# A change to a kernel

A Trainium2 kernel in raw Bass. Each change is traced through the code before it is run; then its result is given, and at the end why.

## The inputs

From the reference program:

~~~python
kernel_name = 'mk_cond_seq_d4_seqx_r8_1e5165'
~~~

The reference program's inputs, by name, type and shape:

~~~text
x: float32 [2, 512, 144]
cond_1152: float32 [2, 144]
L0_cond_w_adaln: float32 [144, 864]
L0_cond_b_adaln: float32 [864]
L0_cond_w_qkv: float32 [144, 432]
L0_cond_b_qkv: float32 [432]
L0_cond_w_proj: float32 [144, 144]
L0_cond_b_proj: float32 [144]
L0_cond_w_gate: float32 [144, 4]
L0_cond_w1: float32 [4, 144, 576]
L0_cond_b1: float32 [4, 576]
L0_cond_w2: float32 [4, 576, 144]
L0_cond_b2: float32 [4, 144]
L1_cond_w_mod: float32 [144, 864]
L1_cond_b_mod: float32 [864]
L1_cond_w_qkv: float32 [144, 432]
L1_cond_b_qkv: float32 [432]
L1_cond_g_q: float32 [9]
L1_cond_g_k: float32 [9]
L1_cond_w_proj: float32 [144, 144]
L1_cond_b_proj: float32 [144]
L1_cond_w1: float32 [144, 576]
L1_cond_b1: float32 [576]
L1_cond_w2: float32 [576, 144]
L1_cond_b2: float32 [144]
L2_cond_W_qkv: float32 [144, 432]
L2_cond_b_qkv: float32 [432]
L2_cond_W_proj: float32 [144, 144]
L2_cond_b_proj: float32 [144]
L2_cond_W_fc1: float32 [144, 576]
L2_cond_b_fc1: float32 [576]
L2_cond_W_fc2: float32 [576, 144]
L2_cond_b_fc2: float32 [144]
L2_cond_W_ada: float32 [144, 864]
L2_cond_b_ada: float32 [864]
L3_cond_P: float32 [144, 64]
L3_cond_W: float32 [2016, 144]
L3_cond_b: float32 [2016]
~~~

## The kernel

This version passes the check below. Parts that the changes do not touch are left out, as marked.

~~~python
from contextlib import ExitStack
import concourse.bass as bass
from concourse import mybir
F32 = mybir.dt.float32
F32R = mybir.dt.float32r
I32 = mybir.dt.int32
ALU = mybir.AluOpType
ACT = mybir.ActivationFunctionType
AX = mybir.AxisListType
RMAX = bass.bass_isa.ReduceOp.max
P = 128
B, N, C = 2, 512, 144
NH, HD = 16, 9
T = N // P
CR = C - P
LAYERS, EXPERTS, TOP_K = 3, 4, 2
FF = 4 * C
FT = FF // P
FR = FF - FT * P
DW = 96
EPS = 1e-6
GRP = 4
G = NH // GRP
S_BANKS, M_BANKS, D_BANKS = 2, 3, 2
PROBS = 8
MAXROW = 3 * HD
VW = HD + 1
BLOCKS = LAYERS * B
STEPS = T * NH
GSTEPS = T * GRP
# ... lines 31 to 33 left out
NM = W2T_AT + C
NMD = N1 + C
NL = 3 * C + C
GATE_AT = NL
NLG = NL + EXPERTS
S = 64
NSKEW = S * (S - 1) // 2
VP = 126
VT = NSKEW // VP
TAYLOR = 12
WCH = 2
SQUARINGS = 16
MLPS = EXPERTS * B + (LAYERS - 1) * B
ITEMS = MLPS + LAYERS
def mlps_of(block):
    layer, b = divmod(block, B)
    return range(EXPERTS * b, EXPERTS * b + EXPERTS) if layer == 0 else [EXPERTS * B + block - B]
def mlp_item(m):
    return 1 + m if m < 2 else m + 2 if m <= EXPERTS * B else m + 3
LAYER_ITEM = [0, 3, EXPERTS * B + 3]
def stages(block):
    out = []
    if block == 0:
        out += [("prep", 1), ("norm", 1, "msa"), ("qkv", 1), ("prep", 2), ("mods", 1, 0), ("prep", 3)]
    if block >= 1:
        out += after_attention(block - 1)
    if block == 1:
        out += [("mods", 1, 1)]
    if block == 2:
        out += [("mods", 2, 0), ("prep", LAYER_ITEM[2])]
    if block == 3:
        out += [("mods", 2, 1)]
    if 1 <= block < BLOCKS - 1:
        out += [("norm", block + 1, "msa"), ("qkv", block + 1)]
    if block == BLOCKS - 1:
        out += [("norm", block - 1, "x"), ("rotate", 0)]
    return out
def after_attention(block):
    out = [("norm", block, "o"), ("proj", block), ("norm", block, "mlp")]
    if block // B == 0:
        out.append(("gate", block))
    for m in mlps_of(block):
        out.append(("mlp", m, block))
    return out
HEAD = [("mods", 0, 0), ("mods", 0, 1), ("prep", 0), ("norm", 0, "msa"), ("qkv", 0)]
TAIL = after_attention(BLOCKS - 1) + [("norm", BLOCKS - 1, "x"), ("rotate", 1)]
WOVEN = [st for block in range(BLOCKS) for st in stages(block)]
BANKS_OF = {"prep": (), "mods": (2,), "norm": (0, 2, 0), "qkv": (2, 2, 2, 2, 2, 2), "proj": (2,), "gate": (1, 0),
            "mlp": (5, 1, 1), "rotate": (2,)}
def due(n):
    block, step = divmod(n, STEPS)
    total = sum(len(BANKS_OF[s[0]]) for s in stages(block))
    first, last = (0 if block == 0 else 4), (STEPS if block == BLOCKS - 1 else STEPS - GSTEPS - 2)
    upto = lambda u: total * max(0, min(u - first, last - first)) // (last - first)
    return upto(step + 1) - upto(step)
QR_CHAIN = [("v", t) for t in range(VT)] + [("v_rows",), ("p_load",)]
QR_CHAIN += [("mgs", j) for j in range(S)] + [("unit_cols",)]
QR_CHAIN += [("lu", j) for j in range(S)] + [("signs",), ("less_one",), ("y",), ("m", 0), ("m", 1)]
EXP_CHAIN = [("skew",), ("scale",)] + [("taylor", n) for n in range(TAYLOR - 1, 0, -1)] + [("turned",)]
EXP_CHAIN += [("square", i) for i in range(SQUARINGS)]
EXP_FROM = 141
def solver_plan():
    plan = [[] for _ in range(BLOCKS * STEPS)]
    for i, part in enumerate(QR_CHAIN):
        plan[2 * i].append(part)
    for i, part in enumerate(EXP_CHAIN):
        plan[EXP_FROM + 4 * i].append(part)
    last = {part: n for n, parts in enumerate(plan) for part in parts}
    assert last[EXP_CHAIN[-1]] < last[("less_one",)] and last[QR_CHAIN[-1]] < BLOCKS * STEPS - GSTEPS
    return plan
SOLVER_PLAN = solver_plan()
SOLVER_BANK = ("v_rows", "p_load", "mgs", "lu", "skew", "taylor", "turned", "square", "y", "m")
MAX_SHARE = [2, 2] + [1] * (GSTEPS - 4) + [0, 0]
TURN_AT = GSTEPS - 2
def max_tiles(step):
    at = sum(MAX_SHARE[:step % GSTEPS])
    return [divmod(i, GRP) for i in range(at, at + MAX_SHARE[step % GSTEPS])]
class Banks:
    def __init__(self, banks, drained):
        self.banks, self.drained, self.n = banks, drained, 0
    def take(self):
        before, i = divmod(self.n, len(self.banks))
        self.n += 1
        return self.banks[i], self.drained[i], before
def idle(ring, stage):
    for n in BANKS_OF[stage]:
        for _ in range(n):
            ring.take()
        yield
class Tally:
    def __init__(self):
        self.n = {}
    def next(self, name):
        self.n[name] = self.n.get(name, 0) + 1
        return self.n[name]
def build(nc, a, out):
    with ExitStack() as ctx:
        def sb(name, shape, dt=F32):
            return ctx.enter_context(nc.sbuf_tensor(name, shape, dt))
        def bank(name):
            return ctx.enter_context(nc.psum_tensor(name, [P, 512], F32))
        def sem(name):
            return ctx.enter_context(nc.semaphore(name))
# ... lines 137 to 142 left out
        h_tok = sb("h_tok", [P, T, P + DW])
# ... lines 144 to 164 left out
        qkv_tok = sb("qkv_tok", [P, T, 3 * C])
# ... lines 166 to 170 left out
        qs_tok = sb("qs_tok", [P, NH, 32], F32R)
        ks_tok = sb("ks_tok", [P, NH, 32], F32R)
        q_t = sb("q_t", [P, 2, G, N], F32R)
        k_t = sb("k_t", [P, 2, G, N], F32R)
        v_aug = sb("v_aug", [P, 2, T, NH * VW + 32])
# ... lines 176 to 223 left out
        v_scratch = nc.dram_tensor("v_scratch", [B * VT, VP], F32, kind="Internal").ap()
# ... lines 225 to 232 left out
        gain_in = sem("gain_in")
        ada_in = sem("ada_in")
        item_in = sem("item_in")
        p_in = sem("p_in")
        w_in = [sem(f"w_in{i}") for i in range(2)]
        scratch_in = sem("scratch_in")
        skew_in = sem("skew_in")
        y_stored = [sem(f"y_stored{i}") for i in range(2)]
        names = ("zeroed ident_ready consts_ready weights_ready c_exp c_wide mods_part mods_full xn_ready "
                 "h_tok_ready h_turned h_hi_ready qkv_full qk_normed stack_ready stack_turned scores_full probs_ready "
                 "pv_done o_copied o_turned o_taken max_full max_turned max_placed proj_full "
                 "gate_full gate_shifted gate_exp up_full g_raw_ready g_lo_ready down_full y_ready "
                 "dve_done pool_done solver_full col_done v_summed "
                 "norm_in norm_out rot_ready").split()
        s = {n: sem(n) for n in names}
        def ring_m():
            return Banks(m_banks, m_drained)
        def ring_d():
            return Banks(d_banks, d_drained)
# ... lines 252 to 301 left out
            def load_item(i):
                if i == 0:
                    sp.wait_ge(s["zeroed"], 1)
                else:
                    sp.wait_ge(s["weights_ready"], i)
                for dst, src in item_dmas[i]:
                    sp.dma_start(dst, src).then_inc(item_in, 16)
            def load_ada(l):
                if l:
                    sp.wait_ge(s["mods_part"], 4 * l)
                w, b = [("L0_cond_w_adaln", "L0_cond_b_adaln"), ("L1_cond_w_mod", "L1_cond_b_mod"),
                        ("L2_cond_W_ada", "L2_cond_b_ada")][l]
                sp.dma_start(ada_a[:, :], a[w][0:P, :]).then_inc(ada_in, 16)
                sp.dma_start(ada_d[0:CR, :], a[w][P:C, :]).then_inc(ada_in, 16)
                sp.dma_start(ada_d[CR:CR + 1, :], a[b].rearrange("(o n) -> o n", o=1)).then_inc(ada_in, 16)
            def load_w(i):
                if i >= 2:
                    sp.wait_ge(s["v_summed"], WCH * (i - 1))
                sp.dma_start(w_rows[:, i % 2, :, :],
                             a["L3_cond_W"].rearrange("(t p) c -> p t c", p=VP)[:, WCH * i:WCH * (i + 1), :])\
                    .then_inc(w_in[i % 2], 16)
# ... lines 323 to 371 left out
        def _(pool):
            ring, mring, seen = ring_d(), ring_m(), Tally()
            done = [0]
            def link(ins):
                done[0] += 1
                ins.then_inc(s["pool_done"], 1)
                pool.wait_ge(s["pool_done"], done[0])
            pool.memset(raw_d[:, :], 0.0).then_inc(s["zeroed"], 1)
            link(pool.memset(ident[:, :], 0.0))
            pool.affine_select(out=ident[:, :], in_=ident[:, :], compare_op=ALU.not_equal, fill=1.0, base=0,
                               pattern=[[-1, P]], channel_multiplier=1).then_inc(s["ident_ready"], 1)
            link(pool.memset(h_tok[:, :, :], 0.0))
            for at in (C, P + 64 + CR):
# ... lines 385 to 398 left out
            for i in range(SQUARINGS):
                pool.memset(pow2[:, i:i + 1], float(2 ** i)).then_inc(s["pool_done"], 1)
            done[0] += SQUARINGS
            pool.memset(skew[:, :, :], 0.0).then_inc(s["consts_ready"], 1)
            def prep(i):
                if i in LAYER_ITEM:
                    l = LAYER_ITEM.index(i)
# ... lines 406 to 418 left out
                pool.tensor_tensor(lo[:, 0:na], raw_a[:, 0:na], hi[:, 0:na].bitcast(F32), ALU.subtract)\
                    .then_inc(s["pool_done"], 1)
                done[0] += 1
                for to, frm, n in cuts:
# ... lines 423 to 429 left out
                pool.wait_ge(s["weights_ready"], i + 1)
            def norm(blk, kind):
                b, l = blk % B, blk // B
                mv = mod[:, b, l % 2, :, :]
                first = 0 if kind == "msa" else 3
                if kind == "o":
                    pool.wait_ge(s["o_taken"], G * (blk + 1))
                    if seen.n.get("norm", 0):
                        pool.wait_ge(s["h_turned"], T * seen.n["norm"])
                seen.next("norm")
                for t in range(T):
                    if kind != "o":
                        pool.wait_ge(s["xn_ready"], seen.next("xn_ready"))
                    tile = h_tok[:, t, 0:C]
                    d2 = h_tok[:, t, P + 32:P + DW].rearrange("p (r w) -> p r w", r=2)[:, :, 0:CR]
                    src = h_tok[:, t, P:C]
                    if kind in ("msa", "mlp"):
                        link(pool.tensor_tensor(tile, tile, mv[:, first + 1, :], ALU.mult))
                        link(pool.tensor_tensor(tile, tile, mv[:, first, :], ALU.add))
                    elif kind == "o":
                        link(pool.tensor_copy(tile, o_tok[:, blk % 2, t, :]))
                    pool.tensor_copy(d2, src.unsqueeze(1).to_broadcast([P, 2, CR]))\
                        .then_inc(s["h_tok_ready"], 1)
                yield
                ring.take(), ring.take()
                yield
                yield
            def qkv(blk):
                l, i2 = blk // B, blk % 2
                def split(t):
                    tile = qkv_tok[:, t, :]
                    heads = lambda at: tile[:, at:at + C].rearrange("p (h d) -> p h d", d=HD)
                    places = lambda to: to[:, :, 0:3 * HD].rearrange("p h (w d) -> p h w d", w=3)
                    if l == 1:
                        pool.wait_ge(s["qk_normed"], seen.next("qk_normed"))
                    else:
                        pool.wait_ge(*copied[t])
                    if seen.n.get("stack", 0):
                        pool.wait_ge(s["stack_turned"], 2 * seen.n["stack"])
                    seen.next("stack")
                    for to, at, w in ((qs_tok, 0, slice(0, 2)), (ks_tok, C, slice(0, 3, 2))):
                        link(pool.tensor_copy(places(to)[:, :, w, :],
                                              heads(at).unsqueeze(2).to_broadcast([P, NH, 2, HD])))
                    pool.tensor_tensor(qs_tok[:, :, 2 * HD:3 * HD], heads(0), qs_tok[:, :, 0:HD].bitcast(F32),
                                       ALU.subtract).then_inc(s["pool_done"], 1)
                    pool.tensor_tensor(ks_tok[:, :, HD:2 * HD], heads(C), ks_tok[:, :, 0:HD].bitcast(F32),
                                       ALU.subtract).then_inc(s["pool_done"], 1)
                    done[0] += 2
                    pool.tensor_copy(v_aug[:, i2, t, 0:NH * VW].rearrange("p (h w) -> p h w", w=VW)[:, :, 0:HD],
                                     heads(2 * C)).then_inc(s["stack_ready"], 1)
                copied = {}
                for slot in range(2 + T):
                    for i in range(2):
                        _, drained, before = ring.take()
                        if slot < 2:
                            copied[2 * slot + i] = (drained, before + 1)
                    if slot >= 2:
                        split(slot - 2)
                    yield
            def mlp(m, blk):
                for slot, banks in enumerate(BANKS_OF["mlp"]):
                    for _ in range(banks):
                        ring.take()
                    if slot == 0 and 1 <= m < MLPS - 1:
                        prep(mlp_item(m + 1))
                    yield
            def solver(step):
                if step[0] in SOLVER_BANK:
                    mring.take()
                if step[0] == "scale":
                    pool.wait_ge(s["norm_in"], 1)
                    pool.partition_all_reduce(rs_norm[:, 1, :], rs_norm[:, 0, :], S, RMAX).then_inc(s["norm_out"], 1)
            walk = {"norm": norm, "qkv": qkv, "mlp": mlp}
            def side(todo):
                for st in todo:
                    if st[0] == "prep":
                        prep(*st[1:])
                    else:
                        yield from walk[st[0]](*st[1:]) if st[0] in walk else idle(ring, st[0])
# ... lines 509 to 519 left out
        def _(act):
            ring, mring, seen = ring_d(), ring_m(), Tally()
            act.wait_ge(c_in, 48)
            act.activation(e_a[:, :], c_a[:, :], ACT.Exp, scale=-1.0).then_inc(s["c_exp"], 1)
            act.activation(e_d[:, :], c_d[:, :], ACT.Exp, scale=-1.0).then_inc(s["c_exp"], 1)
            act.activation(e_row, c_row[:, :, :], ACT.Exp, scale=-1.0).then_inc(s["c_exp"], 1)
            def exps(n):
                if n >= PROBS and n % GRP == 0:
                    act.wait_ge(s["pv_done"], (n - PROBS) // GRP + 1)
                act.wait_ge(s["scores_full"], n + 1)
                act.activation(probs[:, n % PROBS, :], s_banks[n % S_BANKS][:, :], ACT.Exp, scale=HD ** -0.5)\
                    .then_inc(s["probs_ready"], 1)
            def o_copy(grp):
                act.wait_ge(s["pv_done"], T * (grp + 1))
                act.activation(o_t[:, :], o_bank[:, :], ACT.Copy).then_inc(s["o_copied"], 1)
            def norm(blk, kind):
                yield
                (a_bank, _, _), (d_bank, _, _) = ring.take(), ring.take()
                yield
                act.wait_ge(s["h_turned"], T * seen.next("norm"))
                act.activation(h_hi[:, :], a_bank[:, :], ACT.Copy).then_inc(s["h_hi_ready"], 1)
                act.activation(h_d[:, :], d_bank[0:DW, :], ACT.Copy).then_inc(s["h_hi_ready"], 1)
                yield
            def qkv(blk):
                for slot in range(2 + T):
                    taken = ring.take(), ring.take()
                    if slot < 2:
                        for i, (bk, drained, _) in enumerate(taken):
                            act.wait_ge(s["qkv_full"], seen.next("qkv_full"))
                            act.activation(qkv_tok[:, 2 * slot + i, :], bk[:, 0:3 * C], ACT.Copy).then_inc(drained, 1)
                    else:
                        bk, drained, _ = taken[0]
                        act.wait_ge(s["stack_turned"], seen.next("stack_turned"))
                        seen.next("stack_turned")
                        act.activation(q_t[:, blk % 2, :, (slot - 2) * P:(slot - 1) * P],
                                       bk[:, :].rearrange("p (g n) -> p g n", g=G), ACT.Copy).then_inc(drained, 1)
                    yield
            def gate(blk):
                ring.take()
                yield
                act.wait_ge(s["gate_shifted"], seen.next("gate_shifted"))
                act.activation(cw[:, :, :], logits[:, :, :], ACT.Exp).then_inc(s["gate_exp"], 1)
                yield
            def mlp(m, blk):
                for f in range(FT + 1):
                    bk, drained, _ = ring.take()
                    n = seen.next("up_full")
                    act.wait_ge(s["up_full"], n)
                    if n > 2:
                        act.wait_ge(s["g_lo_ready"], n - 2)
                    act.activation(g_raw[:, (n - 1) % 2, :], bk[:, :], ACT.Gelu_apprx_tanh)\
                        .then_inc(s["g_raw_ready"], 1)
                    act.activation(g_hi[:, f, :], bk[:, :], ACT.Gelu_apprx_tanh).then_inc(drained, 1)
                yield
                for pair in range(2):
                    ring.take()
                    yield
            def solver(step):
                if step[0] in SOLVER_BANK:
                    bk, drained, before = mring.take()
                    full = seen.next("solver_full")
                if step[0] == "v_rows":
                    act.wait_ge(drained, before + 1)
                    act.dma_start(v_scratch, v_row[:, :]).then_inc(scratch_in, 16)
                elif step[0] == "p_load":
                    act.wait_ge(s["solver_full"], full)
                    act.activation(q_rows[:, :], bk[0:S, 0:C], ACT.Copy).then_inc(drained, 1)
            walk = {"norm": norm, "qkv": qkv, "gate": gate, "mlp": mlp}
            def side(todo):
                for st in todo:
                    yield from walk[st[0]](*st[1:]) if st[0] in walk else idle(ring, st[0])
# ... lines 591 to 614 left out
        def _(dve):
            ring, mring, seen = ring_d(), ring_m(), Tally()
            done = [0]
            def link(ins):
                done[0] += 1
                ins.then_inc(s["dve_done"], 1)
                dve.wait_ge(s["dve_done"], done[0])
            def rsqrt(y, v, t):
                link(dve.tensor_scalar(y.bitcast(I32), v.bitcast(I32), -0.5, 1597463007.0, ALU.mult, ALU.add))
                for _ in range(3):
                    link(dve.scalar_tensor_tensor(out=t, in0=v, scalar=-0.5, in1=y, op0=ALU.mult, op1=ALU.mult))
                    link(dve.tensor_tensor(t, t, y, ALU.mult))
                    link(dve.scalar_tensor_tensor(out=y, in0=t, scalar=1.5, in1=y, op0=ALU.add, op1=ALU.mult))
# ... lines 628 to 639 left out
            def take_max(grp, t, j):
                bk, drained, _ = mring.take()
                dve.wait_ge(s["max_full"], seen.next("max_full"))
                dve.tensor_reduce(row_max[:, grp % 2, t, MAXROW + 32 * j:MAXROW + 32 * j + 1], bk[:, :], AX.X, ALU.max).then_inc(drained, 1)
            def place_max(grp):
                bk, drained, before = mring.take()
                q = q_t[:, grp // G % 2, grp % G, :]
                dve.wait_ge(s["max_turned"], grp + 1)
                dve.scalar_tensor_tensor(out=q, in0=bk[:, :], scalar=-1.0, in1=q.bitcast(F32), op0=ALU.mult,
                                         op1=ALU.add).then_inc(drained, 1)
                dve.wait_ge(drained, before + 1)
            def o_normalise(grp):
                dve.wait_ge(s["o_turned"], grp + 1)
                view = o_bank[:, :].rearrange("p (t j w) -> p t j w", t=T, j=GRP)
                link(dve.reciprocal(o_rden[:, :, :], view[:, :, :, HD]))
                g = grp % G
                dst = o_tok[:, grp // G % 2, :, g * GRP * HD:(g + 1) * GRP * HD].rearrange("p t (j d) -> p t j d", d=HD)
                dve.tensor_tensor(dst, view[:, :, :, 0:HD], o_rden[:, :, :].unsqueeze(3).to_broadcast([P, T, GRP, HD]),
                                  ALU.mult).then_inc(s["o_taken"], 1)
            def mods(l, b):
                for half in range(2):
                    bk, drained, before = ring.take()
                    dve.wait_ge(s["mods_full"], seen.next("mods_full"))
                    src = bk[:, 0:3 * C].rearrange("p (v c) -> p v c", v=3)
                    dst = mod[:, b, l % 2, 3 * half:3 * half + 3, :]
                    dve.tensor_copy(dst[:, 0:3:2, :], src[:, 0:3:2, :]).then_inc(s["mods_part"], 1)
                    dve.tensor_scalar(dst[:, 1, :], src[:, 1, :], 1.0, None, ALU.add).then_inc(drained, 1)
                    dve.wait_ge(drained, before + 1)
                    dve.wait_ge(s["mods_part"], seen.next("mods_part"))
                yield
            def norm(blk, kind):
                b = blk % B
                if kind != "o":
                    if kind == "msa" and blk < B:
                        dve.wait_ge(x_in[b], 16)
                    if kind != "x":
                        for i in range(T):
                            dve.bn_stats(stat[:, i, :], x_tok[:, b * T + i, :]).then_inc(s["dve_done"], 1)
                        done[0] += T
                        dve.wait_ge(s["dve_done"], done[0])
                        for i in range(T):
                            dve.bn_aggr(mean_var[:, i, :], stat[:, i, :]).then_inc(s["dve_done"], 1)
                        done[0] += T
                        dve.wait_ge(s["dve_done"], done[0])
                        link(dve.tensor_scalar(nwt[:, 1, 0:T], mean_var[:, :, 1], EPS, None, ALU.add))
                        rsqrt(rstd[:, :], nwt[:, 1, 0:T], nwt[:, 0, 0:T])
                    if seen.n.get("norm", 0):
                        dve.wait_ge(s["h_turned"], T * seen.n["norm"])
                    for t in range(T):
                        tile = x_tok[:, b * T + t, :]
                        if kind == "x":
                            ins = dve.tensor_copy(h_tok[:, t, 0:C], tile)
                        else:
                            ins = dve.tensor_scalar(h_tok[:, t, 0:C], tile, mean_var[:, t, 0:1], rstd[:, t:t + 1],
                                                    ALU.subtract, ALU.mult)
                        ins.then_inc(s["xn_ready"], 1)
                seen.next("norm")
                yield
                (a_bank, a_free, _), (d_bank, d_free, _) = ring.take(), ring.take()
                yield
                dve.wait_ge(s["h_hi_ready"], 2 * seen.n["norm"])
                dve.tensor_tensor(h_lo[:, :], a_bank[:, :], h_hi[:, :].bitcast(F32), ALU.subtract)\
                    .then_inc(a_free, 1)
                dve.tensor_tensor(h_d[32:64, :], d_bank[32:64, :], h_d[32:64, :].bitcast(F32), ALU.subtract)\
                    .then_inc(d_free, 1)
                yield
            def qkv(blk):
                l, copied = blk // B, []
                for slot in range(2 + T):
                    taken = ring.take(), ring.take()
                    if slot < 2:
                        copied += [(drained, before + 1) for _, drained, before in taken]
                    if slot < T and l == 1:
                        t = slot
                        if blk == B and t == 0:
                            dve.wait_ge(gain_in, 32)
                        dve.wait_ge(*copied[t])
                        qk = qkv_tok[:, t, 0:2 * C].rearrange("p (h d) -> p h d", d=HD)
                        wide = lambda v: v.unsqueeze(2).to_broadcast([P, 2 * NH, HD])
                        link(dve.tensor_reduce(qk_mean[:, :], qk, AX.X, ALU.add))
                        link(dve.tensor_scalar(qk_mean[:, :], qk_mean[:, :], 1.0 / HD, None, ALU.mult))
                        link(dve.tensor_tensor(qk, qk, wide(qk_mean[:, :]), ALU.subtract))
                        link(dve.tensor_tensor(qk_sq[:, :, :], qk, qk, ALU.mult))
                        link(dve.tensor_reduce(qk_var[:, :], qk_sq[:, :, :], AX.X, ALU.add))
                        link(dve.tensor_scalar(qk_var[:, :], qk_var[:, :], 1.0 / HD, EPS, ALU.mult, ALU.add))
                        rsqrt(qk_rstd[:, :], qk_var[:, :], nwt[:, 0, :])
                        link(dve.tensor_tensor(qk, qk, wide(qk_rstd[:, :]), ALU.mult))
                        g4 = qkv_tok[:, t, 0:2 * C].rearrange("p (w h d) -> p w h d", w=2, d=HD)
                        dve.tensor_tensor(g4, g4, qk_gain[:, :, :].unsqueeze(2).to_broadcast([P, 2, NH, HD]),
                                          ALU.mult).then_inc(s["qk_normed"], 1)
                        dve.wait_ge(s["qk_normed"], seen.next("qk_normed"))
                    if slot >= 2:
                        bk, drained, _ = taken[1]
                        seen.next("stack_turned")
                        dve.wait_ge(s["stack_turned"], seen.next("stack_turned"))
                        dve.tensor_copy(k_t[:, blk % 2, :, (slot - 2) * P:(slot - 1) * P],
                                        bk[:, :].rearrange("p (g n) -> p g n", g=G)).then_inc(drained, 1)
                    yield
            def residual(bk, drained, before, blk, t0, vector):
                b, l = blk % B, blk // B
                gv = mod[:, b, l % 2, vector, :].unsqueeze(1).to_broadcast([P, 2, C])
                dve.tensor_tensor(gated[:, :, :], bk[:, 0:2 * C].rearrange("p (t c) -> p t c", t=2), gv, ALU.mult)\
                    .then_inc(drained, 1)
                dve.wait_ge(drained, before + 1)
                xs = x_tok[:, b * T + t0:b * T + t0 + 2, :]
                link(dve.tensor_tensor(xs, xs, gated[:, :, :], ALU.add))
            def proj(blk):
                for pair in range(2):
                    bk, drained, before = ring.take()
                    dve.wait_ge(s["proj_full"], seen.next("proj_full"))
                    residual(bk, drained, before, blk, 2 * pair, 2)
                yield
            def gate(blk):
                bk, drained, before = ring.take()
                dve.wait_ge(s["gate_full"], seen.next("gate_full"))
                dve.tensor_copy(logits[:, :, :], bk[:, 0:T * EXPERTS].rearrange("p (t e) -> p t e", t=T))\
                    .then_inc(drained, 1)
                dve.wait_ge(drained, before + 1)
                e4 = [P, T, EXPERTS, EXPERTS]
                for i, op in ((0, ALU.is_gt), (1, ALU.is_equal)):
                    for t in range(T):
                        link(dve.tensor_tensor(g_cmp[:, i, EXPERTS * t:EXPERTS * t + EXPERTS, :],
                                               logits[:, t, :].unsqueeze(1).to_broadcast([P, EXPERTS, EXPERTS]),
                                               logits[:, t, :].unsqueeze(2).to_broadcast([P, EXPERTS, EXPERTS]), op))
                eq = g_cmp[:, 1, :, :].rearrange("p (t e) j -> p t e j", t=T)
                link(dve.tensor_tensor(eq, eq, lower[:, :, :].unsqueeze(1).to_broadcast(e4), ALU.mult))
                link(dve.tensor_tensor(g_cmp[:, 0, :, :], g_cmp[:, 0, :, :], g_cmp[:, 1, :, :], ALU.add))
                link(dve.tensor_reduce(g_rank[:, :, :].rearrange("p t e -> p (t e)"), g_cmp[:, 0, :, :], AX.X, ALU.add))
                link(dve.tensor_scalar(g_rank[:, :, :], g_rank[:, :, :], TOP_K - 0.5, None, ALU.is_lt))
                link(dve.tensor_reduce(g_sum[:, :], logits[:, :, :], AX.X, ALU.max))
                dve.tensor_tensor(logits[:, :, :], logits[:, :, :],
                                  g_sum[:, :].unsqueeze(2).to_broadcast([P, T, EXPERTS]), ALU.subtract)\
                    .then_inc(s["gate_shifted"], 1)
                yield
                dve.wait_ge(s["gate_exp"], seen.next("gate_exp"))
                link(dve.tensor_tensor(cw[:, :, :], cw[:, :, :], g_rank[:, :, :], ALU.mult))
                link(dve.tensor_reduce(g_sum[:, :], cw[:, :, :], AX.X, ALU.add))
                link(dve.reciprocal(g_sum[:, :], g_sum[:, :]))
                link(dve.tensor_tensor(cw[:, :, :], cw[:, :, :],
                                       g_sum[:, :].unsqueeze(2).to_broadcast([P, T, EXPERTS]), ALU.mult))
                yield
            def mlp(m, blk):
                for f in range(FT + 1):
                    _, drained, before = ring.take()
                    n = seen.next("g_raw_ready")
                    dve.wait_ge(drained, before + 1)
                    if f < FT:
                        dve.tensor_tensor(g_lo[:, f, :], g_raw[:, (n - 1) % 2, :], g_hi[:, f, :].bitcast(F32),
                                          ALU.subtract).then_inc(s["g_lo_ready"], 1)
                    else:
                        dve.tensor_tensor(g_hi[FR:P, f, :], g_raw[FR:P, (n - 1) % 2, :],
                                          g_hi[FR:P, f, :].bitcast(F32), ALU.subtract)\
                            .then_inc(s["g_lo_ready"], 1)
                yield
                for pair in range(2):
                    bk, drained, before = ring.take()
                    dve.wait_ge(s["down_full"], seen.next("down_full"))
                    if blk // B == 0:
                        e = m % EXPERTS
                        for i in range(2):
                            t = 2 * pair + i
                            src, w = bk[:, i * C:(i + 1) * C], cw[:, t, e:e + 1]
                            if e == 0:
                                ins = dve.tensor_scalar(moe[:, t, :], src, w, None, ALU.mult)
                            else:
                                ins = dve.scalar_tensor_tensor(out=moe[:, t, :], in0=src, scalar=w,
                                                               in1=moe[:, t, :], op0=ALU.mult, op1=ALU.add)
                            if i == 0:
                                link(ins)
                        ins.then_inc(drained, 1)
                        dve.wait_ge(drained, before + 1)
                    else:
                        residual(bk, drained, before, blk, 2 * pair, 5)
                    if blk // B == 0 and e == EXPERTS - 1 and pair == 1:
                        b, l = blk % B, blk // B
                        gv = mod[:, b, l % 2, 5, :].unsqueeze(1).to_broadcast([P, T, C])
                        link(dve.tensor_tensor(moe[:, :, :], moe[:, :, :], gv, ALU.mult))
                        xs = x_tok[:, b * T:(b + 1) * T, :]
                        link(dve.tensor_tensor(xs, xs, moe[:, :, :], ALU.add))
                    yield
# ... lines 820 to 836 left out
            def solver(step, meanwhile):
# ... lines 838 to 841 left out
                def drain(ins):
                    ins.then_inc(drained, 1)
                    dve.wait_ge(drained, before + 1)
# ... lines 845 to 860 left out
                elif kind == "mgs":
# ... lines 862 to 872 left out
                    meanwhile()
                    dve.wait_ge(s["dve_done"], done[0])
                    link(dve.reciprocal(s_small[:, 1:2], s_small[:, 3:4]))
                    link(dve.tensor_scalar(s_small[:, 2:3], s_small[:, 0:1], s_small[:, 1:2], neg_after[:, j:j + 1],
# ... lines 877 to 886 left out
                elif kind == "lu":
# ... lines 888 to 894 left out
                    meanwhile()
                    dve.wait_ge(s["dve_done"], done[0])
                    link(dve.reciprocal(s_small[:, 1:2], s_small[:, 0:1]))
                    link(dve.tensor_scalar(s_small[:, 2:3], lu[:, j:j + 1], s_small[:, 1:2], neg_after[:, j:j + 1],
# ... lines 899 to 961 left out
                    link(dve.tensor_tensor(m_lo[:, b, :], bk[:, 0:C], m_hi[:, b, :].bitcast(F32), ALU.subtract))
                    link(dve.tensor_copy(m_d[:, b, :], bk[0:DW, 256:256 + C]))
                    drain(dve.tensor_tensor(m_d[64:DW, b, :], bk[64:DW, 256:256 + C],
                                            m_d[64:DW, b, :].bitcast(F32), ALU.subtract))
            walk = {"mods": mods, "norm": norm, "qkv": qkv, "proj": proj, "gate": gate, "mlp": mlp,
                    "rotate": rotate}
            def side(todo):
                for st in todo:
                    yield from walk[st[0]](*st[1:]) if st[0] in walk else idle(ring, st[0])
            dve.wait_ge(s["consts_ready"], 1)
            for _ in side(HEAD):
                pass
            for t in range(T):
                for j in range(GRP):
                    take_max(0, t, j)
            place_max(0)
            woven = side(WOVEN)
            for n in range(BLOCKS * STEPS + 1):
                grp = n // GSTEPS
                if n % GSTEPS == 5 and grp > 0:
                    o_normalise(grp - 1)
                maxima = list(max_tiles(n)) if grp + 1 < BLOCKS * G else []
                def next_max():
                    if maxima:
                        take_max(grp + 1, *maxima.pop(0))
# ... lines 987 to 1000 left out
        def _(pe):
# ... lines 1002 to 1005 left out
            def take(r):
                bk, drained, before = r.take()
                if before:
                    pe.wait_ge(drained, before)
                return bk, (drained, before + 1)
            def linear(dst, h, w_hi, w_lo, w_d):
                h1, h2, hd = h
                pe.matmul(dst, h1, w_hi, start=True, stop=False)
                pe.matmul(dst, h2, w_hi, start=False, stop=False)
                pe.matmul(dst, h1, w_lo, start=False, stop=False)
                return pe.matmul(dst, hd, w_d, start=False, stop=True)
            def h_tile(t):
                cols = slice(t * P, (t + 1) * P)
                return h_hi[:, cols], h_lo[:, cols], h_d[:, cols]
            def scores(n):
                grp, kt, j = n // GSTEPS, n % GSTEPS // GRP, n % GRP
                par, g = grp // G % 2, grp % G
                rows = slice(32 * j, 32 * j + 32)
                if n % GSTEPS == 0:
                    pe.wait_ge(*placed[grp])
                if n >= S_BANKS:
                    pe.wait_ge(s["probs_ready"], n - S_BANKS + 1)
                pe.matmul(s_banks[n % S_BANKS][:, :], k_t[rows, par, g, kt * P:(kt + 1) * P], q_t[rows, par, g, :],
                          start=True, stop=True).then_inc(s["scores_full"], 1)
            def max_scores(grp, t, j):
                par, g = grp // G % 2, grp % G
                rows = slice(32 * j, 32 * j + 32)
                if grp % G == 0 and t == 0 and j == 0:
                    for w in stacks[grp // G]:
                        pe.wait_ge(*w)
                bk, _ = take(mring)
                pe.matmul(bk[:, :], q_t[rows, par, g, t * P:(t + 1) * P], k_t[rows, par, g, :],
                          start=True, stop=True).then_inc(s["max_full"], 1)
            def max_turn(grp):
                for i in range(M_BANKS):
                    pe.wait_ge(m_drained[i], (mring.n + M_BANKS - 1 - i) // M_BANKS)
                bk, placed[grp] = take(mring)
                for t in range(T):
                    ins = pe.transpose(bk[:, t * P:(t + 1) * P], row_max[:, grp % 2, t, :], ident[:, :])
                ins.then_inc(s["max_turned"], 1)
            def pv(quad):
                grp, kt = quad // T, quad % T
                par, g = grp // G % 2, grp % G
                pe.wait_ge(s["probs_ready"], GRP * (quad + 1))
                if kt == 0 and grp > 0:
                    pe.wait_ge(s["o_taken"], grp)
                for j in range(GRP):
                    at = (g * GRP + j) * VW
                    ins = pe.matmul(o_bank[32 * j:32 * j + 32, :], v_aug[:, par, kt, at:at + 32],
                                    probs[:, (GRP * quad + j) % PROBS, :],
                                    start=(kt == 0), stop=(kt == T - 1), skip_group_check=True)
                ins.then_inc(s["pv_done"], 1)
            def o_turn(grp):
                pe.wait_ge(s["o_copied"], grp + 1)
                for t in range(T):
                    ins = pe.transpose(o_bank[:, t * P:(t + 1) * P], o_t[:, t * P:(t + 1) * P], ident[:, :])
                ins.then_inc(s["o_turned"], 1)
            def mods(l, b):
                for half in range(2):
                    bk, _ = take(ring)
                    pe.wait_ge(ada_in, 48 * (l + 1))
                    pe.wait_ge(s["c_wide"], 2)
                    cols = slice(3 * C * half, 3 * C * (half + 1))
                    pe.matmul(bk[:, 0:3 * C], c_wide_a[:, b, :], ada_a[:, cols], start=True, stop=False)
                    pe.matmul(bk[:, 0:3 * C], c_wide_d[:, b, :], ada_d[:, cols], start=False, stop=True)\
                        .then_inc(s["mods_full"], 1)
                yield
            def norm(blk, kind):
                yield
                (a_bank, a_done), (d_bank, d_done) = take(ring), take(ring)
                for t in range(T):
                    n = seen.next("h_tok_ready")
                    pe.wait_ge(s["h_tok_ready"], n)
                    cols = slice(t * P, (t + 1) * P)
                    pe.transpose(a_bank[:, cols], h_tok[:, t, 0:P], ident[:, :])
                    pe.transpose(d_bank[0:DW, cols], h_tok[:, t, P:P + DW], ident[:, :]).then_inc(s["h_turned"], 1)
                    if t == 1:
                        yield
                h_ready[:] = [a_done, d_done]
                yield
            def h_wait():
                for w in h_ready:
                    pe.wait_ge(*w)
            def qkv(blk):
                l = blk // B
                stacks[blk] = []
                for slot in range(2 + T):
                    if slot < 2:
                        for t in (2 * slot, 2 * slot + 1):
                            bk, _ = take(ring)
                            if t == 0:
                                h_wait()
                                pe.wait_ge(s["weights_ready"], LAYER_ITEM[l] + 1)
                            linear(bk[:, 0:3 * C], h_tile(t), lay_hi[:, l % 2, 0:3 * C], lay_lo[:, l % 2, 0:3 * C],
                                   lay_d[:, l % 2, 0:3 * C]).then_inc(s["qkv_full"], 1)
                    else:
                        (qb, q_done), (kb, k_done) = take(ring), take(ring)
                        pe.wait_ge(s["stack_ready"], seen.next("stack_ready"))
                        for bk, src in ((qb, qs_tok), (kb, ks_tok)):
                            for g in range(G):
                                ins = pe.transpose(bk[:, g * P:(g + 1) * P],
                                                   src[:, g * GRP:(g + 1) * GRP, :].rearrange("p h w -> p (h w)")
                                                   .bitcast(F32), ident[:, :])
                            ins.then_inc(s["stack_turned"], 1)
                        stacks[blk] += [q_done, k_done]
                    yield
            def pair_linear(bk, pair, parts, signal):
                for i in range(2):
                    ins = linear(bk[:, i * C:(i + 1) * C], h_tile(2 * pair + i), *parts)
                ins.then_inc(signal, 1)
            def proj(blk):
                l = blk // B
                cols = slice(3 * C, 4 * C)
                for pair in range(2):
                    bk, _ = take(ring)
                    h_wait()
                    pair_linear(bk, pair, (lay_hi[:, l % 2, cols], lay_lo[:, l % 2, cols], lay_d[:, l % 2, cols]),
                                s["proj_full"])
                yield
            def gate(blk):
                bk, _ = take(ring)
                h_wait()
                cols = slice(GATE_AT, NLG)
                for t in range(T):
                    ins = linear(bk[:, t * EXPERTS:(t + 1) * EXPERTS], h_tile(t), lay_hi[:, 0, cols],
                                 lay_lo[:, 0, cols], lay_d[:, 0, cols])
                ins.then_inc(s["gate_full"], 1)
                yield
                yield
            def mlp(m, blk):
                i = m % 2
                for f in range(FT + 1):
                    bk, _ = take(ring)
                    if f == 0:
                        h_wait()
                        pe.wait_ge(s["weights_ready"], mlp_item(m) + 1)
                    c = slice(f * P, (f + 1) * P)
                    pe.matmul(bk[:, :], ff_hi[:, i, c], h_hi[:, :], start=True, stop=False)
                    pe.matmul(bk[:, :], ff_hi[:, i, c], h_lo[:, :], start=False, stop=False)
                    pe.matmul(bk[:, :], ff_lo[:, i, c], h_hi[:, :], start=False, stop=False)
                    pe.matmul(bk[:, :], ff_d[:, i, c], h_d[:, :], start=False, stop=True)\
                        .then_inc(s["up_full"], 1)
                yield
                for pair in range(2):
                    bk, _ = take(ring)
                    pe.wait_ge(s["g_lo_ready"], (FT + 1) * (m + 1))
                    for k in range(2):
                        t = 2 * pair + k
                        dst, cols = bk[:, k * C:(k + 1) * C], slice(t * P, (t + 1) * P)
                        for f in range(FT):
                            w = slice(W2_AT + f * C, W2_AT + (f + 1) * C)
                            pe.matmul(dst, g_hi[:, f, cols], ff_hi[:, i, w], start=(f == 0), stop=False)
                            pe.matmul(dst, g_lo[:, f, cols], ff_hi[:, i, w], start=False, stop=False)
                            pe.matmul(dst, g_hi[:, f, cols], ff_lo[:, i, w], start=False, stop=False)
                        w = slice(W2T_AT, NM)
                        pe.matmul(dst, g_hi[:, FT, cols], ff_hi[:, i, w], start=False, stop=False)
                        pe.matmul(dst, g_hi[0:FR, FT, cols], ff_lo[0:FR, i, w], start=False, stop=False)
                        ins = pe.matmul(dst, ones_r[:, :], ff_d[:, i, N1:NMD], start=False, stop=True)
                    ins.then_inc(s["down_full"], 1)
                    yield
            def rotate(b):
                for pair in range(2):
                    bk, _ = take(ring)
                    h_wait()
                    pe.wait_ge(*m_ready[b])
                    pair_linear(bk, pair, (m_hi[:, b, :], m_lo[:, b, :], m_d[:, b, :]), s["proj_full"])
                yield
# ... lines 1173 to 1230 left out
                    ins = pe.matmul(bk[0:DW, 256:256 + C], u_d[:, :], y_t[:, b, :], start=True, stop=True)
                    m_ready[b] = ready
                ins.then_inc(s["solver_full"], 1)
                last[chain] = ready
            walk = {"mods": mods, "norm": norm, "qkv": qkv, "proj": proj, "gate": gate, "mlp": mlp,
                    "rotate": rotate}
            def side(todo):
                for st in todo:
                    yield from walk[st[0]](*st[1:]) if st[0] in walk else idle(ring, st[0])
            pe.wait_ge(s["ident_ready"], 1)
            pe.wait_ge(s["consts_ready"], 1)
            for _ in side(HEAD):
                pass
            for t in range(T):
                for j in range(GRP):
                    max_scores(0, t, j)
            max_turn(0)
            woven = side(WOVEN)
            for n in range(BLOCKS * STEPS):
                grp = n // GSTEPS
# ... lines 1251 to 1268 left out
def kernel(**inputs):
# ... lines 1270 to 1274 left out
    for name, value in inputs.items():
        v = _np.ascontiguousarray(value)
        arrays[f"in_{name}_dram"] = v
        args[name] = nc.dram_tensor(f"in_{name}_dram", v.shape, mybir.dt.from_np(v.dtype), kind="ExternalInput").ap()
    out = nc.dram_tensor("out_0_dram", (B, N, C), F32, kind="ExternalOutput").ap()
# ... lines 1280 to 1283 left out
~~~

## The check

Each version is built for the chip and then run in the instruction-level simulator with its race detector on. The run must end, and the outputs must be finite and agree with the reference within bounds. A version can fail by a data race, a semaphore race, a deadlock, NaN or inf, wrong values, a read of memory that it has not written, or a refusal by the build. The simulator fills memory that was never written with NaN and refuses most reads of bytes that still belong to an earlier tile.

## Change 1, to the kernel above

~~~diff
--- before.py
+++ after.py
@@ -54,7 +54,7 @@
 def stages(block):
     out = []
     if block == 0:
-        out += [("prep", 1), ("norm", 1, "msa"), ("qkv", 1), ("prep", 2), ("mods", 1, 0), ("prep", 3)]
+        out += [("mods", 0, 1), ("norm", 1, "msa"), ("qkv", 1), ("prep", 1), ("prep", 2), ("mods", 1, 0), ("prep", 3)]
     if block >= 1:
         out += after_attention(block - 1)
     if block == 1:
@@ -75,7 +75,7 @@
     for m in mlps_of(block):
         out.append(("mlp", m, block))
     return out
-HEAD = [("mods", 0, 0), ("mods", 0, 1), ("prep", 0), ("norm", 0, "msa"), ("qkv", 0)]
+HEAD = [("mods", 0, 0), ("prep", 0), ("norm", 0, "msa"), ("qkv", 0)]
 TAIL = after_attention(BLOCKS - 1) + [("norm", BLOCKS - 1, "x"), ("rotate", 1)]
 WOVEN = [st for block in range(BLOCKS) for st in stages(block)]
 BANKS_OF = {"prep": (), "mods": (2,), "norm": (0, 2, 0), "qkv": (2, 2, 2, 2, 2, 2), "proj": (2,), "gate": (1, 0),
@@ -239,7 +239,7 @@
         skew_in = sem("skew_in")
         y_stored = [sem(f"y_stored{i}") for i in range(2)]
         names = ("zeroed ident_ready consts_ready weights_ready c_exp c_wide mods_part mods_full xn_ready "
-                 "h_tok_ready h_turned h_hi_ready qkv_full qk_normed stack_ready stack_turned scores_full probs_ready "
+                 "h_tok_ready h_turned h_hi_ready qkv_full qk_normed hi_ready stack_ready stack_turned scores_full probs_ready "
                  "pv_done o_copied o_turned o_taken max_full max_turned max_placed proj_full "
                  "gate_full gate_shifted gate_exp up_full g_raw_ready g_lo_ready down_full y_ready "
                  "dve_done pool_done solver_full col_done v_summed "
@@ -455,36 +455,16 @@
                 yield
                 yield
             def qkv(blk):
-                l, i2 = blk // B, blk % 2
-                def split(t):
-                    tile = qkv_tok[:, t, :]
-                    heads = lambda at: tile[:, at:at + C].rearrange("p (h d) -> p h d", d=HD)
-                    places = lambda to: to[:, :, 0:3 * HD].rearrange("p h (w d) -> p h w d", w=3)
-                    if l == 1:
-                        pool.wait_ge(s["qk_normed"], seen.next("qk_normed"))
-                    else:
-                        pool.wait_ge(*copied[t])
-                    if seen.n.get("stack", 0):
-                        pool.wait_ge(s["stack_turned"], 2 * seen.n["stack"])
-                    seen.next("stack")
-                    for to, at, w in ((qs_tok, 0, slice(0, 2)), (ks_tok, C, slice(0, 3, 2))):
-                        link(pool.tensor_copy(places(to)[:, :, w, :],
-                                              heads(at).unsqueeze(2).to_broadcast([P, NH, 2, HD])))
-                    pool.tensor_tensor(qs_tok[:, :, 2 * HD:3 * HD], heads(0), qs_tok[:, :, 0:HD].bitcast(F32),
-                                       ALU.subtract).then_inc(s["pool_done"], 1)
-                    pool.tensor_tensor(ks_tok[:, :, HD:2 * HD], heads(C), ks_tok[:, :, 0:HD].bitcast(F32),
-                                       ALU.subtract).then_inc(s["pool_done"], 1)
-                    done[0] += 2
-                    pool.tensor_copy(v_aug[:, i2, t, 0:NH * VW].rearrange("p (h w) -> p h w", w=VW)[:, :, 0:HD],
-                                     heads(2 * C)).then_inc(s["stack_ready"], 1)
-                copied = {}
                 for slot in range(2 + T):
-                    for i in range(2):
-                        _, drained, before = ring.take()
-                        if slot < 2:
-                            copied[2 * slot + i] = (drained, before + 1)
-                    if slot >= 2:
-                        split(slot - 2)
+                    ring.take(), ring.take()
+                    if 1 <= slot <= T:
+                        t = slot - 1
+                        heads = lambda at: qkv_tok[:, t, at:at + C].rearrange("p (h d) -> p h d", d=HD)
+                        pool.wait_ge(s["hi_ready"], 3 * seen.next("hi_ready"))
+                        pool.tensor_tensor(qs_tok[:, :, 2 * HD:3 * HD], heads(0), qs_tok[:, :, 0:HD].bitcast(F32),
+                                           ALU.subtract).then_inc(s["stack_ready"], 1)
+                        pool.tensor_tensor(ks_tok[:, :, HD:2 * HD], heads(C), ks_tok[:, :, 0:HD].bitcast(F32),
+                                           ALU.subtract).then_inc(s["stack_ready"], 1)
                     yield
             def mlp(m, blk):
                 for slot, banks in enumerate(BANKS_OF["mlp"]):
@@ -541,9 +521,11 @@
                 act.activation(h_d[:, :], d_bank[0:DW, :], ACT.Copy).then_inc(s["h_hi_ready"], 1)
                 yield
             def qkv(blk):
+                copied = []
                 for slot in range(2 + T):
                     taken = ring.take(), ring.take()
                     if slot < 2:
+                        copied += [(drained, before + 1) for _, drained, before in taken]
                         for i, (bk, drained, _) in enumerate(taken):
                             act.wait_ge(s["qkv_full"], seen.next("qkv_full"))
                             act.activation(qkv_tok[:, 2 * slot + i, :], bk[:, 0:3 * C], ACT.Copy).then_inc(drained, 1)
@@ -553,6 +535,24 @@
                         seen.next("stack_turned")
                         act.activation(q_t[:, blk % 2, :, (slot - 2) * P:(slot - 1) * P],
                                        bk[:, :].rearrange("p (g n) -> p g n", g=G), ACT.Copy).then_inc(drained, 1)
+                    if 1 <= slot <= T:
+                        t = slot - 1
+                        tile = qkv_tok[:, t, :]
+                        heads = lambda at: tile[:, at:at + C].rearrange("p (h d) -> p h d", d=HD)
+                        places = lambda to: to[:, :, 0:3 * HD].rearrange("p h (w d) -> p h w d", w=3)
+                        if blk // B == 1:
+                            act.wait_ge(s["qk_normed"], seen.next("qk_normed"))
+                        else:
+                            act.wait_ge(*copied[t])
+                        if seen.n.get("stack_turned", 0):
+                            act.wait_ge(s["stack_turned"], 2 * seen.n.get("stack", 0))
+                        seen.next("stack")
+                        act.activation(v_aug[:, blk % 2, t, 0:NH * VW].rearrange("p (h w) -> p h w", w=VW)[:, :, 0:HD],
+                                       heads(2 * C), ACT.Copy).then_inc(s["hi_ready"], 1)
+                        for to, at, w in ((qs_tok, 0, slice(0, 2)), (ks_tok, C, slice(0, 3, 2))):
+                            act.activation(places(to)[:, :, w, :],
+                                           heads(at).unsqueeze(2).to_broadcast([P, NH, 2, HD]), ACT.Copy)\
+                                .then_inc(s["hi_ready"], 1)
                     yield
             def gate(blk):
                 ring.take()
@@ -685,6 +685,8 @@
                         rsqrt(rstd[:, :], nwt[:, 1, 0:T], nwt[:, 0, 0:T])
                     if seen.n.get("norm", 0):
                         dve.wait_ge(s["h_turned"], T * seen.n["norm"])
+                    else:
+                        dve.wait_ge(s["consts_ready"], 1)
                     for t in range(T):
                         tile = x_tok[:, b * T + t, :]
                         if kind == "x":
@@ -968,7 +970,6 @@
             def side(todo):
                 for st in todo:
                     yield from walk[st[0]](*st[1:]) if st[0] in walk else idle(ring, st[0])
-            dve.wait_ge(s["consts_ready"], 1)
             for _ in side(HEAD):
                 pass
             for t in range(T):
@@ -1073,6 +1074,9 @@
             def norm(blk, kind):
                 yield
                 (a_bank, a_done), (d_bank, d_done) = take(ring), take(ring)
+                if not h_ready:
+                    pe.wait_ge(s["ident_ready"], 1)
+                    pe.wait_ge(s["consts_ready"], 1)
                 for t in range(T):
                     n = seen.next("h_tok_ready")
                     pe.wait_ge(s["h_tok_ready"], n)
@@ -1100,6 +1104,7 @@
                                    lay_d[:, l % 2, 0:3 * C]).then_inc(s["qkv_full"], 1)
                     else:
                         (qb, q_done), (kb, k_done) = take(ring), take(ring)
+                        seen.next("stack_ready")
                         pe.wait_ge(s["stack_ready"], seen.next("stack_ready"))
                         for bk, src in ((qb, qs_tok), (kb, ks_tok)):
                             for g in range(G):
@@ -1237,8 +1242,6 @@
             def side(todo):
                 for st in todo:
                     yield from walk[st[0]](*st[1:]) if st[0] in walk else idle(ring, st[0])
-            pe.wait_ge(s["ident_ready"], 1)
-            pe.wait_ge(s["consts_ready"], 1)
             for _ in side(HEAD):
                 pass
             for t in range(T):
~~~

### Trace

1. The diff, in its order.
- `stages(0)` gains `("mods", 0, 1)` in front and moves `("prep", 1)` behind `("qkv", 1)`; it touches ring D, `mod`, `mods_part`, and the item order.
- `HEAD` loses `("mods", 0, 1)`.
- A semaphore `hi_ready` is added.
- Pool `qkv` keeps only the two subtractions, at slots 1 to 4, each incrementing `stack_ready`. The three copies, the `qk_normed`/`copied`/`stack_turned` waits and the links go.
- ACT `qkv` gains `copied`, those waits, and three copies into `v_aug`, `qs_tok` and `ks_tok`.
- DVE: `consts_ready` moves into the first `norm`.
- PE: `ident_ready` and `consts_ready` move into the first `norm`; `stack_ready` is now counted by two.

2. Ring positions. `mods` takes two banks and yields once. PE and DVE take them in `mods`, ACT and Pool in `idle`. All four engines walk the same lists, so the bank sequence stays identical. Block 0 now has 1+3+6+1 = 11 yields instead of 10. `due` recomputes `total`, from first=0 to last=64-16-2=46, so all eleven slots are spent by step 46, before block 1's first maxima. Elsewhere the largest total is 31 over 42 steps, at most one slot per step.

3. Does anything read `mod[:, 1, 0]` before the moved `mods(0, 1)`? HEAD's `norm(0)` uses b=0. `norm(1)` follows `mods(0, 1)` on DVE, which ends with `dve.wait_ge(drained, before + 1)` and the `mods_part` wait. Pool reads `mv` only after `xn_ready`, incremented later by DVE. Closed. `ada_a` is not overwritten early either: `load_ada(1)` waits for `mods_part` 4, the second half of `mods(0, 1)`, whose matmuls are then complete.

4. `hi_ready`, first trips. ACT slot 0 copies tiles 0 and 1. At slot 1, t=0: `act.wait_ge(*copied[0])`; `stack_turned` is unseen, so there is no second wait; three copies bring `hi_ready` to 3. Pool slot 1 waits for 3 and takes `stack_ready` to 2. PE slot 2 advances its tally twice and waits for 2. It transposes q (`stack_turned` 1) and k (2). ACT slot 2 waits for 1 and copies `q_t`; then for t=1 it waits for 2*1=2 and overwrites `qs_tok`/`ks_tok`. No transpose is still reading them.

5. Middle and last trips. Slot 4: ACT waits for 5, then for 6 for t=3, and `hi_ready` reaches 12. Pool waits for 12 and `stack_ready` reaches 8. PE slot 5 waits for 8, and ACT slot 5 waits for 7. In the next block slot 1, `stack`=4 gives a wait for 8, already the required value. Counts match across blocks. Can a later increment meet Pool's wait? ACT's next copies need the pair of transposes, which need Pool's two subtractions. No semaphore race.

6. Visibility. `copied[t]` guards ACT's read of its own `qkv_tok` writes in layers 0 and 2. In layer 1 `qk_normed` does: DVE itself waited on `copied[t]` before normalising, at slot t, while ACT uses it at slot t+1. That tally is ACT's own and advances once per tile; the DVE increments come in order. Pool's read of normalised q and k follows ACT through `hi_ready`.

7. Overwrite of `qkv_tok` by the next block's ACT copy. Pool read tile 3 before `stack_ready` 8; PE transposed after it; ACT waited for `stack_turned` 7. Its later overwrite is therefore ordered after Pool's read. DVE writes only after the new drain value, so it follows as well.

8. Write ranges. With HD=9, ACT fills qs columns 0:18 and Pool 18:27; ACT fills ks 0:9 and 18:27 and Pool 9:18. The same values reach the same places as before. The ACT copy takes SBUF input, a zero-step broadcast and an F32R output; nothing touches PSUM from Pool. Copy is among the cheap functions that, per the Trainium skill's ScalarE page, appear in every table set.

9. `v_aug` and initial contents. ACT writes `v_aug` for blk at slot 1, where Pool did so at slot 2. Is `pv` of blk-2 finished? `qkv_full` comes from PE late in block blk-1, after the previous block's attention steps and its `o_taken` consumer chain, since `norm(blk-1, "o")` and its followers precede the qkv stage. Pool's initial memsets precede `consts_ready`; PE waits for that in the first norm before `qkv_full`, which ACT awaits. The ordering is transitive. PE's own `v_aug` read is behind `stack_ready`, which is behind `hi_ready` 3n, including the `v_aug` copy.

10. Moved constant waits. DVE's first norm reads `x_tok`, uses scratch, then waits for `consts_ready` before writing `h_tok`. Later DVE constants come after HEAD. PE before its norm only runs `mods(0, 0)`, reading `ada_*` and `c_wide_*`. Could Pool initialise part of `c_wide_d`? The lines that fill it are left out, but DVE published `c_wide` ahead of its old `consts_ready` wait, so its base fill was already ordered without that semaphore. The initial value of `h_ready` is unprinted; `h_ready[:] = [...]` makes it a list, and the test fits an empty start.

11. Deadlock inside qkv. ACT slot s needs PE slot s and DVE slot s-1; Pool slot s needs ACT slot s; PE slot s+1 needs Pool slot s. Slot 3 on PE needs the q bank, drained by ACT before its new waits, and the k bank, drained by DVE, which waits only for slot-2 transposes. No cycle. With at most one slot per step, DVE slot s-1 belongs to an earlier step.

12. SP order. `prep(1)` moves from the first advance of block 0 to the one after `qkv(1)`, around step 42, so `load_item(2)`, waiting for `weights_ready` 2, is released late. `load_ada(1)` is also released only in block 0. If SP issues needed `load_w` chunks behind either, the solver's `v` steps (0 to 30) would stall everything. SP's call order is left out, so this stays an open risk and not a finding. The item order 0, 1, 2, 3 is kept, and `mlp(0)` in block 1 has its weights by then.

13. Removed Pool links. The two subtractions write disjoint buffers and no longer touch `pool_done`; `done[0]` drops with them, so later link values agree. Their inputs come from ACT behind `hi_ready`.

14. Weighing. No printed line gives a race, a wrong count or a wrong value. The riskiest new access is ACT overwriting `qs_tok`, closed by `act.wait_ge(s["stack_turned"], 2 * seen.n.get("stack", 0))`. The leading remaining danger is a deadlock through SP's unseen order. The forecast is a pass.

Verdict before the run: it passes the check (chance of passing: 77 in 100).

### Result

The version passed the check.

## Why change 1 passed

A near version failed with a data race:

~~~text
RaceCondition: Single-core race (core 0)
WRITE(h_tok) without proper synchronization with prior op WRITE(h_tok) which is Pool instruction #9, but this WRITE is only synchronized with Pool instructions through #4.
Prior Instruction I-430 :  PL Memset out=[dt.float32@h_tok_set:[[896, 128], [1, 896]]] mode=Const constant=0  update:S[pool_done]++1
[cut]
~~~

From that version to this one:

~~~diff
--- before.py
+++ after.py
@@ -686,4 +686,6 @@
                     if seen.n.get("norm", 0):
                         dve.wait_ge(s["h_turned"], T * seen.n["norm"])
+                    else:
+                        dve.wait_ge(s["consts_ready"], 1)
                     for t in range(T):
                         tile = x_tok[:, b * T + t, :]
@@ -971,5 +973,4 @@
             for _ in side(HEAD):
                 pass
-            dve.wait_ge(s["consts_ready"], 1)
             for t in range(T):
                 for j in range(GRP):
~~~

Change 1 removes DVE's `consts_ready` wait from in front of HEAD, yet HEAD holds DVE's first write of `h_tok`. Pool clears the same tile with `link(pool.memset(h_tok[:, :, :], 0.0))`. `xn_ready` orders Pool after DVE, not DVE after this memset. In the first norm `seen.n.get("norm", 0)` is 0, so the `h_turned` wait is skipped. The new `else:` branch, `dve.wait_ge(s["consts_ready"], 1)`, supplies the order. Pool has already waited in `link` for the `h_tok` memset before it issues the `skew` memset that increments `consts_ready`.

The near version has that wait only after `for _ in side(HEAD)`. Its message names Pool's memset #9 of `h_tok`, 896 elements per partition (4 * 224), and a later write of `h_tok` synchronized with Pool only through #4. The message does not print the second instruction. It is likely the `dve.tensor_scalar(h_tok[:, t, 0:C], ...)` of the first norm.

The rule comes from the code and the message: a write on another engine needs a wait that implies completion of the earlier write. The moved copies hold as well: `hi_ready` 3n covers all three ACT copies, and ACT waits for `stack_turned` 2n before overwriting tile n's stacks.

On a chip. No chip run of this version is shown, and a pass in the simulator leaves that open.

The trace in hindsight. The forecast was right. Step 10 decided it: DVE waits for `consts_ready` "before writing `h_tok`". Steps 4 and 5 close the moved copies.

Step 9 is false in "`norm(blk-1, "o")` and its followers precede the qkv stage": `stages(blk-1)` runs `after_attention(blk-2)` before `qkv(blk)`, so it is `norm(blk-2, "o")`. Step 11 is false in "waits only for slot-2 transposes": in layer 1 DVE's slot 2 first waits for `copied[2]` and its own chain. Step 12 is false in "around step 42": 11 slots over 46 steps put the eleventh advance, which reaches `prep(1)`, at step 45.

Steps 9, 10 and 12 rested on left-out lines: the `v_aug` memset, the `c_wide` fill and SP's order. The result settles these doubts for the simulator.

To carry over. When a start-up wait is moved from before a prologue into it, list each engine's first read and first write of every buffer another engine initialises, and check that the moved wait stands before both on the first trip, where the steady-state wait is skipped.
